# A change to a kernel

A Trainium2 kernel in raw Bass. Each change is traced through the code before it is run; then its result is given, and at the end why.

## The inputs

From the reference program:

~~~python
kernel_name = 'mk_gnn_resnorm_d2_gnn_r16_25a2c8'
~~~

The reference program's inputs, by name, type and shape:

~~~text
x: float32 [3125, 256]
src: int32 [103125]
dst: int32 [103125]
L0_gnn_Wq: float32 [256, 256]
L0_gnn_bq: float32 [256]
L0_gnn_Wk: float32 [256, 256]
L0_gnn_bk: float32 [256]
L0_gnn_Wv: float32 [256, 256]
L0_gnn_bv: float32 [256]
L0_gnn_Wp: float32 [256, 256]
L0_gnn_bp: float32 [256]
L0_gnn_ln_g: float32 [256]
L0_gnn_ln_b: float32 [256]
L0_gnn_W1: float32 [1024, 256]
L0_gnn_b1: float32 [1024]
L0_gnn_W2: float32 [256, 1024]
L0_gnn_b2: float32 [256]
L1_gnn_W_s: float32 [256, 256]
L1_gnn_W_t: float32 [256, 256]
L1_gnn_W_attn: float32 [1, 256]
L1_gnn_W_fc: float32 [256, 256]
L1_gnn_b_fc: float32 [256]
~~~

## The kernel

This version passes the check below. Parts that the changes do not touch are left out, as marked.

~~~python
from contextlib import ExitStack
import numpy as np
import concourse.bass as bass
from concourse import mybir
ALU = mybir.AluOpType
ACT = mybir.ActivationFunctionType
AX = mybir.AxisListType.X
F32 = mybir.dt.float32
BF16 = mybir.dt.bfloat16
I32 = mybir.dt.int32
P = 128
N_NODES = 3125
C = 256
H = 8
HD = C // H
FF = 4 * C
KC = C // P
NF = FF // P
E_DRAWN = 50000
N_EDGES = 2 * E_DRAWN + N_NODES
W = -(-N_NODES // P)
NP = W * P
FAKE = NP - 1
T = -(-N_EDGES // P)
TB = -(-T // P)
TPAD = TB * P
G = 12
PAIRS = G // 2
RING = 3
HALVES = PAIRS // RING
R = 2 * RING
CW = C + 2
DT = 13
WCOLS = 5
NB = 5
EPS = 1e-5
SLOPE = 0.2
CLIP = 10.0 * float(HD) ** 0.5
SCORE_SCALE = 1.0 / float(HD) ** 0.5
FAR = 3.0e38
SPREAD = 60.0
assert T % DT == 0 and W % NB == 0 and TPAD >= T + 2 * G and PAIRS == RING * HALVES
def build(nc, io):
    ctx = ExitStack()
    with ctx:
        def sb(name, shape, dt=F32):
            return ctx.enter_context(nc.sbuf_tensor("sb_" + name, shape, dt))
        def psum(name, shape, dt=F32):
            return ctx.enter_context(nc.psum_tensor("ps_" + name, shape, dt))
        def sem(name):
            return ctx.enter_context(nc.semaphore(name))
        def dram(name, shape, dt=F32):
            return nc.dram_tensor(name, shape, dt, kind="Internal").ap()
# ... lines 54 to 103 left out
        wtab = sb("wtab", [1, WCOLS * W], I32)
# ... lines 105 to 156 left out
        split_v = sem("split_v")
        q_ready = sem("q_ready")
        gathered = [[sem(f"gathered{L}_{j}") for j in range(G)] for L in range(3)]
        idx_in = [[sem(f"idx_in{L}_{p}") for p in range(PAIRS)] for L in range(3)]
        pool_seen = sem("pool_seen")
        slots_free = [sem(f"slots_free{L}") for L in range(3)]
        drow_in = [sem(f"drow_in{L}") for L in range(2)]
        far = [sem(f"far{L}") for L in range(2)]
        far_e = sem("far_e")
        iotaw_set = sem("iotaw_set")
        hot_t = [sem(f"hot_t{L}") for L in range(2)]
        hot = [sem(f"hot{L}") for L in (0, 1)]
        expd = [sem(f"expd{L}") for L in range(2)]
        dgs = sem("dgs")
        mul1 = sem("mul1")
        red1 = sem("red1")
        clp1 = sem("clp1")
        exp1 = sem("exp1")
        msg1 = sem("msg1")
        summed = sem("summed")
        opened = [sem(f"opened{L}") for L in (0, 1)]
        nd = sem("nd")
        xw_in = sem("xw_in")
        nv = sem("nv")
        na = sem("na")
        nt = sem("nt")
        npl = sem("npl")
        proj_stored = sem("proj_stored")
        t_ready = sem("t_ready")
        zs = sem("zs")
        ev = sem("ev")
        ea = sem("ea")
        ep = sem("ep")
        slow_flag = sem("slow_flag")
        sv = sem("sv")
        slow_max = sem("slow_max")
        slow_all = sem("slow_all")
# ... lines 194 to 197 left out
        dsplit = sem("dsplit")
        sp_seen, act_seen = sem("sp_seen"), sem("act_seen")
        dve_seen = sem("dve_seen")
        feat_stored = sem("feat_stored")
# ... lines 202 to 205 left out
        CONSTS = [
# ... lines 207 to 220 left out
        GRAPH = [(src_i[:], io["src"]), (dst_i[:], io["dst"]), (dst_rows, io["dst_r"].rearrange("(b p) e -> p b e", p=P))]
        CONST_ALL = 16 * len(CONSTS)
        GRAPH_ALL = 16 * len(GRAPH)
        def window(eng, w):
            most = -(-T // G) + 1
            first = eng.value_load(wtab[0:1, bass.ds(w * WCOLS, 1)], min_val=0, max_val=T - 1)
            groups = eng.value_load(wtab[0:1, bass.ds(w * WCOLS + 1, 1)], min_val=2, max_val=most)
            before = eng.value_load(wtab[0:1, bass.ds(w * WCOLS + 2, 1)], min_val=0, max_val=W * most)
            return first, groups, before
        def last_group(eng, w):
            return eng.value_load(wtab[0:1, bass.ds(w * WCOLS + 3, 1)], min_val=0, max_val=W * (-(-T // G) + 1))
        def next_first(eng, w):
            return eng.value_load(wtab[0:1, bass.ds(w * WCOLS + 4, 1)], min_val=0, max_val=T - 1)
        def first_tile(first, k):
            return nc.s_assert_within(first + k * G, 0, T - 1 + G, skip_runtime_bounds_check_because="a window's groups start at its tiles, which are below T, but for one group of padding")
        def flight(p):
            return 2 * (p % RING), 2 * (p % RING) + 1
        def places(p):
            return slice(2 * (p % RING), 2 * (p % RING) + 2)
        def flat(ap):
            return ap.rearrange("p o c -> p (o c)")
        def steps(names):
            return {n: i + 1 for i, n in enumerate(names)}
        def batch_steps(names):
            out, n = {}, 0
            for name in names:
                if name.endswith("*"):
                    for i in range(NB):
                        n += 1
                        out[name[:-1], i] = n
                else:
                    n += 1
                    out[name] = n
            return out, n
        NVS, NV = batch_steps(["load", "xm*", "st0*", "mv0*", "rs0", "h*", "xs*", "st1*", "mv1*", "rs1", "x1*", "dot*"])
        NAS, NA = batch_steps(["aggT*", "sqrt0", "hT*", "hid*", "sqrt1", "x1T*", "rows*"])
        NTS, NT = batch_steps(["aggT*", "y*", "hT*", "hid0", "hid1", "mlp0", "hid2", "mlp1", "hid3", "mlp2", "hid4", "mlp3", "mlp4",
                               "x1T*", "proj*"])
        NPS, NPL = batch_steps(["xbp", "xr", "xrb", "x1"])
        NDS = steps(["den0", "den1", "den2", "agg"])
        ND = len(NDS)
        GVS = steps(["agg", "y0", "y1", "st", "mv", "rs", "out"])
        GV = len(GVS)
        GAS = steps(["aggT", "sqrt"])
        GA = len(GAS)
        GTS = steps(["aggT", "y"])
        GT = len(GTS)
        FVS = steps(["d75", "den0", "den1", "den2", "feat"])
# ... lines 269 to 278 left out
        def _(sp):
# ... lines 280 to 290 left out
            def group_tables(L, with_rows):
                def indices(tile, p):
                    sp.dma_start(idx[:, 2 * p:2 * p + 2], io["src"][:, bass.ds(tile + 2 * p, 2)]).then_inc(idx_in[L][p], 16)
                def load_rows(u, t0):
                    sp.wait_ge(far[L], u + 1)
                    sp.sem_inc(sp_seen, 1)
                    sp.dma_start(drow[:].rearrange("p j e -> p (j e)"),
                                 io["dst_r"][bass.ds(t0, R), :].rearrange("j e -> (j e)").partition_broadcast(P)).then_inc(drow_in[L], 16)
                def next_indices(v, tile, h):
                    for p in range(h * RING, (h + 1) * RING):
                        sp.wait_ge(gathered[L][2 * p], v * 16 + 16)
                        sp.sem_inc(sp_seen, 1)
                        sp.wait_ge(gathered[L][2 * p + 1], v * 16 + 16)
                        sp.sem_inc(sp_seen, 1)
                        indices(tile, p)
# ... lines 306 to 317 left out
                for p in range(PAIRS):
                    indices(start, p)
                def ahead(v, this, after):
                    for h in range(HALVES):
                        if with_rows:
                            u = v * HALVES + h + 1
                            load_rows(u, this + R if h == 0 else after)
                        next_indices(v, after, h)
# ... lines 326 to 353 left out
        def _(pool):
# ... lines 355 to 359 left out
            def gathers(L, rows, width):
                with pool.Fori(0, W) as w:
                    first, groups, before = window(pool, w)
                    with pool.Fori(0, groups) as k:
                        v = pool.snap(before + k)
                        for p in range(PAIRS):
                            pool.wait_ge(idx_in[L][p], v * 16 + 16)
                            pool.wait_ge(slots_free[L], v * PAIRS + p + 1)
                            pool.sem_inc(pool_seen, 1)
                            for j in (2 * p, 2 * p + 1):
# ... lines 370 to 399 left out
        def _(pe):
            pe.wait_ge(s_const, CONST_ALL)
            with pe.Fori(0, W // NB) as it:
                for s in range(NB):
                    pe.wait_ge(xt_in[s], it * 16 + 16)
                    pe.wait_ge(qkv_out, it * (2 * NB) + (2 * (s - 2) if s >= 3 else 0) + 1)
                    b = 2 * (s % 3)
                    for k in range(KC):
# ... lines 408 to 410 left out
                    mm.then_inc(xt_used, 1)
            pe.wait_ge(wtab_done, 1)
            def expand(L, width, w, v, p):
                pe.wait_ge(hot_t[L], v * PAIRS + p + 2)
                if L == 0:
                    pe.wait_ge(mul1, v * PAIRS + p + 1)
                else:
                    pe.wait_ge(slots_free[1], v * PAIRS + p + 1 + PAIRS - RING)
                for j in flight(p):
                    for a in range(3):
                        mm = pe.matmul(px[:, j, 0:width], onehot_t[:, j, :], flat(parts[:, bass.ds(w, 1), a, 0:width]),
                                       start=(a == 0), stop=(a == 2))
                mm.then_inc(expd[L], 1)
            def open_window(L, width, w):
                pe.wait_ge(opened[L], w + 1)
                pe.matmul(pa[:, 0:width], zeros[:, 0:P], zeros[:, P:P + width], start=True, stop=True, skip_group_check=True)
            def sum_pair(v, p):
                pe.wait_ge(hot[0], v * PAIRS + p + 2)
                pe.wait_ge(msg1, v * PAIRS + p + 1)
                for j in flight(p):
                    mm = pe.matmul(pa[:, 0:C + H], onehot[:, j, :], msg[:, j, :], start=False, stop=True, skip_group_check=True)
                mm.then_inc(summed, 1)
            pe.wait_ge(q_ready, 1)
            with pe.Fori(0, W) as w:
                first, groups, before = window(pe, w)
                expand(0, C, w, before, 0)
                expand(0, C, w, before, 1)
                open_window(0, C + H, w)
                with pe.Fori(0, groups - 1) as k:
                    v = pe.snap(before + k)
                    for p in range(PAIRS):
                        expand(0, C, w, *((v, p + 2) if p + 2 < PAIRS else (v + 1, p + 2 - PAIRS)))
                        sum_pair(v, p)
                v = last_group(pe, w)
                for p in range(PAIRS):
                    if p + 2 < PAIRS:
                        expand(0, C, w, v, p + 2)
                    sum_pair(v, p)
            def transposed(bank, rows_s):
                for c in range(KC):
                    mm = pe.transpose(bank[:, c * P:(c + 1) * P], rows_s[:, c * P:(c + 1) * P], ident[:])
                mm.then_inc(nt, 1)
            with pe.Fori(0, W // NB) as it:
                def after_act(name, s=None):
                    pe.wait_ge(na, it * NA + NAS[name if s is None else (name, s)])
                def after_dve(name, s=None):
                    pe.wait_ge(nv, it * NV + NVS[name if s is None else (name, s)] + 1)
                after_dve("load")
                for s in range(NB):
                    if s >= 2:
                        after_act("aggT", s - 2)
                    transposed(tbank[s % 2], hn[:, s])
                for s in range(NB):
                    after_act("aggT", s)
                    if s >= 2:
                        after_dve("xm", s - 2)
                    for c in range(KC):
# ... lines 468 to 474 left out
                def mlp_in(s):
                    after_act("hT", s)
                    if s >= 2:
                        after_act("hid", s - 2)
                    for f in range(NF):
                        for c in range(KC):
                            mm = pe.matmul(px[:, 2 * (s % 2) + f // 4, (f % 4) * P:(f % 4 + 1) * P], w1[:, c, f * P:(f + 1) * P],
                                           tr[:, s, c, :], start=(c == 0), stop=(c == KC - 1))
                    mm.then_inc(nt, 1)
                def mlp_out(s):
                    after_act("hid", s)
                    if s >= 2:
                        after_dve("xs", s - 2)
                    for f in range(NF):
                        mm = pe.matmul(px[:, 4 + s % 2, 0:C], hid[:, s % 2, f, :], w2[:, f, :], start=(f == 0), stop=(f == NF - 1))
                    mm.then_inc(nt, 1)
# ... lines 491 to 508 left out
            with pe.Fori(0, W) as w:
                first, groups, before = window(pe, w)
                with pe.Fori(0, groups) as k:
                    v = pe.snap(before + k)
                    for p in range(PAIRS):
                        expand(1, CW, w, v, p)
            pe.wait_ge(ea, 1)
            pe.matmul(pn[0:3 * W, 0:P], zeros[:, 0:3 * W], zeros[:, P:2 * P], start=True, stop=True, skip_group_check=True)
            with pe.Fori(0, T // DT // 2) as it:
                for b in range(2):
                    pe.wait_ge(dv, it * 10 + 5 * b + 5)
                    for j in range(DT):
                        mm = pe.matmul(pn[0:3 * W, 0:P], hi_ex[:, b, j].rearrange("p a n -> p (a n)"), lo_hot[:, b, j, :],
                                       start=False, stop=True, skip_group_check=True)
                    mm.then_inc(dpe, 1)
            pe.wait_ge(fv, FVS["d75"])
            pe.matmul(pn[:, P:P + W], d75[:], pick[:], start=True, stop=True).then_inc(fpe, 1)
            with pe.Fori(0, W) as w:
                first, groups, before = window(pe, w)
                open_window(1, C, w)
                with pe.Fori(0, groups) as k:
                    v = pe.snap(before + k)
                    for p in range(PAIRS):
                        pe.wait_ge(hot[1], v * PAIRS + p + 1)
                        for i in (0, 1):
                            j = 2 * p + i
                            pe.wait_ge(gathered[2][j], v * 16 + 16)
                            mm = pe.matmul(pa[:, 0:C], onehot[:, flight(p)[i], :], gat[2][:, j, 0:C], start=False, stop=True, skip_group_check=True)
                        mm.then_inc(slots_free[2], 1)
                pe.wait_ge(gv, w * GV + GVS["agg"])
                for c in range(KC):
                    mm = pe.transpose(pn[:, c * P:(c + 1) * P], agg[:, c * P:(c + 1) * P], ident[:])
                mm.then_inc(gt, 1)
                pe.wait_ge(ga, w * GA + GAS["aggT"])
                for c in range(KC):
                    mm = pe.matmul(pn[:, C:2 * C], tr[:, 0, c, :], wfc[:, c, :], start=(c == 0), stop=(c == KC - 1))
                mm.then_inc(gt, 1)
        @block.scalar
        def _(act):
            for s in range(NB):
                act.sem_inc(kv_stored[s], 1)
            with act.Fori(0, W // NB) as it:
                for s in range(NB):
                    act.wait_ge(kv_row_ready, it * NB + s + 1)
                    act.dma_start(kv_rows[bass.ds(it * (NB * P) + s * P, P), :], stage[:, s, :]).then_inc(kv_stored[s], 16)
            act.wait_ge(wtab_done, 1)
            for L in (0, 1):
                act.sem_inc(far[L], 1)
                act.sem_inc(hot_t[L], 1)
            def node_distances(L, w, u):
                act.wait_ge(drow_in[L], u * 16 + 16)
                act.wait_ge(hot_t[L], u * RING + 1)
                act.sem_inc(act_seen, 1)
                act.activation(away_t[:], drow[:], ACT.Abs, bias=nnode[:, bass.ds(w, 1)]).then_inc(far[L], 1)
            def node_onehots(L, v, p):
                if p % RING == 0:
                    act.wait_ge(far[L], v * HALVES + p // RING + 2)
                act.wait_ge(expd[L], v * PAIRS + p + 1)
                act.activation(onehot_t[:, places(p), :], away_t[:, places(p), :], ACT.Relu, bias=1.0, scale=-1.0).then_inc(hot_t[L], 1)
            def edge_distances(t0, p):
                for i, j in enumerate(flight(p)):
                    ins = act.activation(away[:, j, :], iota_w[:], ACT.Abs, bias=ndst_f[:, bass.ds(t0 + (2 * p + i), 1)])
                ins.then_inc(far_e, 1)
            def edge_onehots(v, p):
                act.wait_ge(far_e, v * PAIRS + p + 1)
                act.wait_ge(summed, v * PAIRS + p + 1)
                act.activation(onehot[:, places(p), :], away[:, places(p), :], ACT.Relu, bias=1.0, scale=-1.0).then_inc(hot[0], 1)
            def exps(v, p):
                act.wait_ge(clp1, v * PAIRS + p + 1)
                act.wait_ge(summed, v * PAIRS + p + 1)
                act.activation(msg[:, places(p), C:C + H], score[:, p % RING], ACT.Exp, scale=SCORE_SCALE).then_inc(exp1, 1)
            with act.Fori(0, W) as w:
                first, groups, before = window(act, w)
                act.wait_ge(hot[0], before * PAIRS + 1)
                act.sem_inc(act_seen, 1)
                act.activation(iota_w[:], iota[:], ACT.Identity, bias=wlo[:, bass.ds(w, 1)]).then_inc(iotaw_set, 1)
                act.wait_ge(iotaw_set, w + 1)
                t0 = first_tile(first, 0)
                node_distances(0, w, before * HALVES)
                for p in range(RING):
                    node_onehots(0, before, p)
                    edge_distances(t0, p)
                edge_onehots(before, 0)
                edge_onehots(before, 1)
                def group(v, t0, t1=None):
                    for p in range(PAIRS):
                        exps(v, p)
                        if p + RING < PAIRS or t1 is not None:
                            n_v, n_p, n_t = (v, p + RING, t0) if p + RING < PAIRS else (v + 1, p + RING - PAIRS, t1)
                            if n_p % RING == 0:
                                node_distances(0, w, n_v * HALVES + n_p // RING)
                            node_onehots(0, n_v, n_p)
                            edge_distances(n_t, n_p)
                        if p + 2 < PAIRS:
                            edge_onehots(v, p + 2)
                        elif t1 is not None:
                            edge_onehots(v + 1, p + 2 - PAIRS)
                with act.Fori(0, groups - 1) as k:
                    group(act.snap(before + k), act.snap(first_tile(first, k)), act.snap(first_tile(first, k + 1)))
                group(last_group(act, w), act.snap(first_tile(first, groups - 1)))
            with act.Fori(0, W // NB) as it:
                def after_pe(name, s=None):
                    act.wait_ge(nt, it * NT + NTS[name if s is None else (name, s)])
                def after_dve(name, s=None):
                    act.wait_ge(nv, it * NV + NVS[name if s is None else (name, s)] + 1)
                for s in range(NB):
                    after_pe("aggT", s)
                    act.copy(tr[:, s], tbank[s % 2][:, 0:C].rearrange("p (k n) -> p k n", k=KC)).then_inc(na, 1)
                after_dve("mv0", NB - 1)
                act.activation(rstd[:, 0, :], mv[:, :, 1], ACT.Sqrt, bias=eps[:, 0:1]).then_inc(na, 1)
                for s in range(NB):
                    after_pe("hT", s)
                    for c in range(KC):
                        ins = act.activation(tr[:, s, c, :], tbank[s % 2][:, c * P:(c + 1) * P], ACT.Identity, bias=lnb[:, c:c + 1], scale=lng[:, c:c + 1])
                    ins.then_inc(na, 1)
                for s in range(NB):
                    after_pe(f"hid{s}")
                    if s >= 2:
# ... lines 627 to 640 left out
            with act.Fori(0, W) as w:
                first, groups, before = window(act, w)
                with act.Fori(0, groups) as k:
                    v = act.snap(before + k)
                    for p in range(PAIRS):
                        if p % RING == 0:
                            node_distances(1, w, v * HALVES + p // RING)
                        node_onehots(1, v, p)
            act.wait_ge(ev, 6)
            act.activation(e_all[:], e_all[:], ACT.Exp, bias=shift[:, 0:1]).then_inc(ea, 1)
# ... lines 651 to 666 left out
        def _(dve):
# ... lines 668 to 678 left out
            dve.wait_ge(tables, 6)
            dve.tensor_tensor(hit[:], hit2[:, 0], hit2[:, 1], ALU.mult).then_inc(tables, 1)
            dve.wait_ge(tables, 7)
            dve.tensor_tensor(hit2[:], hit[:].unsqueeze(1).broadcast_to([P, 2, W, TB]), tcon[:, 2:4], ALU.mult).then_inc(tables, 1)
            dve.wait_ge(tables, 8)
            dve.tensor_reduce(span[:], hit2[:], AX, ALU.max).then_inc(tables, 1)
            dve.tensor_scalar(ndst_f[:], dst_i[:], -1.0, None, ALU.mult).then_inc(tables, 1)
            dve.tensor_copy(src_f[:], src_i[:]).then_inc(tables, 1)
            dve.wait_ge(tables, 10)
# ... lines 688 to 690 left out
            dve.wait_ge(tables, 13)
            dve.scalar_tensor_tensor(out=src_lob[:], in0=src_hi[:], scalar=float(-P), in1=src_f[:], op0=ALU.mult, op1=ALU.add).then_inc(tables, 1)
            dve.tensor_scalar(attn_lo[:], attn[:], SLOPE, None, ALU.mult).then_inc(tables, 1)
            dve.tensor_scalar(attn_hi[:], attn[:], 1.0 - SLOPE, None, ALU.mult).then_inc(tables, 1)
            dve.memset(e_all[:], 0.0).then_inc(tables, 1)
            dve.memset(wide[:, :, C + 1:C + 2], 1.0).then_inc(tables, 1)
# ... lines 697 to 701 left out
            def link(ins):
                nonlocal n
                n += 1
                ins.then_inc(tables, 1)
                dve.wait_ge(tables, n)
            link(dve.tensor_scalar(wf[:, 0], start, -1.0, float(TPAD), ALU.mult, ALU.add))
            link(dve.tensor_scalar(wf[:, 0], wf[:, 0], float(T - 1), None, ALU.min))
            link(dve.tensor_tensor(wf[:, 1], end, wf[:, 0], ALU.subtract))
            link(dve.tensor_scalar(wf[:, 1], wf[:, 1], float(G - 1), float(2 * G), ALU.add, ALU.max))
            link(dve.tensor_scalar(wf[:, 1], wf[:, 1], 1.0 / G, -0.5 + 0.5 / G, ALU.mult, ALU.add))
            link(dve.tensor_scalar(wf[:, 1], wf[:, 1], 8388608.0, None, ALU.add))
            link(dve.tensor_scalar(wf[:, 1], wf[:, 1], -8388608.0, None, ALU.add))
# ... lines 714 to 718 left out
            link(dve.tensor_copy(wf[:, 4, W - 1:W], wf[:, 0, W - 1:W]))
            link(dve.tensor_copy(wtab[:].rearrange("o (w a) -> o a w", a=WCOLS), wf[:]))
            dve.sem_inc(wtab_done, 1)
            dve.sem_inc(qkv_out, 1)
# ... lines 723 to 731 left out
            def split(width, base):
                m = base
                for a in range(3):
                    dve.tensor_copy(parts[:, :, a, 0:width], wide[:, :, 0:width]).then_inc(split_v, 1)
                    m += 1
                    dve.wait_ge(split_v, m)
                    if a < 2:
                        dve.tensor_tensor(wide[:, :, 0:width], wide[:, :, 0:width], parts[:, :, a, 0:width], ALU.subtract).then_inc(split_v, 1)
                        m += 1
                        dve.wait_ge(split_v, m)
                return m
            dve.wait_ge(qkv_out, 2 * W + 1)
            m = split(C, 0)
            dve.sem_inc(q_ready, 1)
            dve.sem_inc(summed, RING)
            dve.sem_inc(opened[0], 1)
            dve.sem_inc(mul1, RING)
            dve.sem_inc(slots_free[0], PAIRS)
            dve.sem_inc(slots_free[1], PAIRS)
            dve.sem_inc(expd[0], RING)
            dve.sem_inc(expd[1], RING)
            dve.sem_inc(hot[0], 1)
            dve.sem_inc(proj_stored, 1)
            def products(v, p):
                dve.wait_ge(expd[0], v * PAIRS + p + 1 + RING)
                for j in (2 * p, 2 * p + 1):
                    dve.wait_ge(gathered[0][j], v * 16 + 16)
                dve.tensor_tensor(prod[:, p % 2].rearrange("p (j c) -> p j c", j=2), px[:, places(p), 0:C],
                                  gat[0][:, 2 * p:2 * p + 2, 0:C], ALU.mult).then_inc(mul1, 1)
            def scores(v, p):
                dve.wait_ge(mul1, v * PAIRS + p + 1 + RING)
                dve.tensor_reduce(score[:, p % RING], prod[:, p % 2].rearrange("p (j h d) -> p j h d", j=2, h=H), AX, ALU.add).then_inc(red1, 1)
                dve.wait_ge(red1, v * PAIRS + p + 1)
                dve.tensor_scalar(score[:, p % RING], score[:, p % RING], CLIP, -CLIP, ALU.min, ALU.max).then_inc(clp1, 1)
            def messages(v, p):
                dve.wait_ge(exp1, v * PAIRS + p + 1)
                dve.tensor_tensor(msg[:, places(p), 0:C].rearrange("p j (h d) -> p j h d", h=H),
                                  gat[0][:, 2 * p:2 * p + 2, C:2 * C].rearrange("p j (h d) -> p j h d", h=H),
                                  msg[:, places(p), C:C + H].unsqueeze(3).broadcast_to([P, 2, H, HD]),
                                  ALU.mult).then_inc(msg1, 1)
            def freed(v, p):
                dve.wait_ge(msg1, v * PAIRS + p + 1)
                dve.sem_inc(slots_free[0], 1)
            with dve.Fori(0, W) as w:
                first, groups, before = window(dve, w)
                products(before, 0)
                scores(before, 0)
                with dve.Fori(0, groups - 1) as k:
                    v = dve.snap(before + k)
                    for p in range(PAIRS):
                        n_v, n_p = (v, p + 1) if p + 1 < PAIRS else (v + 1, 0)
                        products(n_v, n_p)
                        messages(v, p)
                        scores(n_v, n_p)
                        freed(v, p)
                v = last_group(dve, w)
                for p in range(PAIRS):
                    if p + 1 < PAIRS:
                        products(v, p + 1)
                    messages(v, p)
                    if p + 1 < PAIRS:
                        scores(v, p + 1)
                    freed(v, p)
                dve.wait_ge(summed, (before + groups) * PAIRS + RING)
                dve.tensor_scalar(den[:, 0], pa[:, C:C + H], 0.0, None, ALU.is_equal).then_inc(nd, 1)
                dve.wait_ge(nd, w * ND + NDS["den0"])
                dve.tensor_tensor(den[:, 1], den[:, 0], pa[:, C:C + H], ALU.add).then_inc(nd, 1)
                dve.wait_ge(nd, w * ND + NDS["den1"])
                dve.reciprocal(den[:, 2], den[:, 1]).then_inc(nd, 1)
                dve.wait_ge(nd, w * ND + NDS["den2"])
                dve.tensor_tensor(flat(wide[:, bass.ds(w, 1), 0:C]).rearrange("p (h d) -> p h d", h=H), pa[:, 0:C].rearrange("p (h d) -> p h d", h=H),
                                  den[:, 2].unsqueeze(2).broadcast_to([P, H, HD]), ALU.mult).then_inc(nd, 1)
                dve.wait_ge(nd, w * ND + NDS["agg"])
                dve.sem_inc(opened[0], 1)
            dve.sem_inc(nv, 1)
            dve.memset(row[:, :, C + 1:C + 2], 0.0).then_inc(split_v, 1)
            m += 1
            with dve.Fori(0, W // NB) as it:
                def at(name, s=None):
                    return it * NV + NVS[name if s is None else (name, s)] + 1
                def after_pe(name, s=None):
                    dve.wait_ge(nt, it * NT + NTS[name if s is None else (name, s)])
                dve.wait_ge(npl, it * NPL + 1)
                dve.tensor_copy(hn[:], wide[:, bass.ds(it * NB, NB), 0:C]).then_inc(nv, 1)
                dve.wait_ge(npl, it * NPL + NPS["xbp"] + 1)
                for s in range(NB):
                    after_pe("y", s)
                    dve.tensor_tensor(xm[:, s], px[:, 4 + s % 2, 0:C], xs[:, s], ALU.add).then_inc(nv, 1)
                for s in range(NB):
                    dve.wait_ge(nv, at("xm", s))
                    dve.bn_stats(stats[:, s], xm[:, s]).then_inc(nv, 1)
                for s in range(NB):
                    dve.wait_ge(nv, at("st0", s))
# ... lines 825 to 829 left out
                for s in range(NB):
                    dve.tensor_scalar(hn[:, s], xm[:, s], mv[:, s, 0:1], rstd[:, 1, s:s + 1], ALU.subtract, ALU.mult).then_inc(nv, 1)
                dve.wait_ge(npl, it * NPL + NPS["xrb"] + 1)
                for s in range(NB):
# ... lines 834 to 845 left out
                for s in range(NB):
                    dve.tensor_scalar(hn[:, s], xs[:, s], mv[:, s, 0:1], rstd[:, 1, s:s + 1], ALU.subtract, ALU.mult).then_inc(nv, 1)
                for s in range(NB):
                    dve.wait_ge(na, it * NA + NAS["rows", s])
                    dve.scalar_tensor_tensor(out=prod[:, 0, 0:C], in0=px[:, s % 4, 0:C], scalar=1.0, in1=attn_lo[:], op0=ALU.mult, op1=ALU.mult,
                                             accum_out=row[:, s, C:C + 1])
                    dve.scalar_tensor_tensor(out=prod[:, 1, 0:C], in0=px[:, s % 4, C:2 * C], scalar=1.0, in1=attn_lo[:], op0=ALU.mult, op1=ALU.mult,
                                             accum_out=flat(wide[:, bass.ds(it * NB + s, 1), C:C + 1])).then_inc(nv, 1)
                    dve.wait_ge(nv, at("dot", s))
# ... lines 855 to 857 left out
            ZSTEPS = RING + R + 4
            with dve.Fori(0, W) as w:
                first, groups, before = window(dve, w)
                with dve.Fori(0, groups) as k:
                    v = dve.snap(before + k)
                    t0 = dve.snap(first_tile(first, k))
                    for half in range(HALVES):
                        base = (v * HALVES + half) * ZSTEPS
                        def rows(p):
                            dve.wait_ge(expd[1], v * PAIRS + p + 1 + RING)
                            for j in (2 * p, 2 * p + 1):
                                dve.wait_ge(gathered[1][j], v * 16 + 16)
                            dve.tensor_tensor(zbuf[:, places(p), :], px[:, places(p), 0:CW], gat[1][:, 2 * p:2 * p + 2, :], ALU.add).then_inc(zs, 1)
                        def attend(p, count):
                            dve.wait_ge(zs, base + count)
                            dve.sem_inc(slots_free[1], 1)
                            for i, j in enumerate(flight(p)):
                                at = ((p % RING) % 2 == 0) * C
                                dve.scalar_tensor_tensor(out=prod[:, i, at:at + C], in0=zbuf[:, j, 0:C], scalar=0.0, in1=attn_hi[:],
                                                         op0=ALU.max, op1=ALU.mult, accum_out=dots[:, 0, j:j + 1]).then_inc(zs, 1)
                        p = half * RING
                        rows(p)
# ... lines 880 to 886 left out
                        dve.wait_ge(zs, base + RING + R + 1)
                        dve.tensor_tensor(dots[:, 2], dots[:, 1], zbuf[:, :, C + 1], ALU.mult).then_inc(zs, 1)
                        dve.wait_ge(zs, base + RING + R + 2)
                        some = e_all[:, bass.ds(t0 + half * R, R)]
# ... lines 891 to 896 left out
            dve.wait_ge(sv, 2)
            dve.tensor_scalar(rng[:, 1:2], dots[:, 0, 0:1], -1.0, None, ALU.mult).then_inc(ev, 1)
            dve.wait_ge(ep, 1)
            dve.tensor_tensor(dots[:, 1, 0:1], rng_all[:, 0:1], rng_all[:, 1:2], ALU.add).then_inc(ev, 1)
            dve.wait_ge(ev, 3)
            dve.tensor_scalar(slow_i[:], dots[0:1, 1, 0:1], SPREAD, None, ALU.is_gt).then_inc(ev, 1)
            dve.tensor_scalar(shift[:], rng_all[:, 0:1], -1.0, None, ALU.mult).then_inc(ev, 1)
            dve.wait_ge(ev, 5)
            dve.sem_inc(slow_flag, 1)
# ... lines 906 to 909 left out
            with dve.If_ne(slow, 0):
                dve.memset(count, 0.0).then_inc(sv, 1)
                dve.memset(m_edge, 0.0).then_inc(sv, 1)
                with dve.Fori(0, NP) as node:
                    dve.wait_ge(sv, node * 4 + 4)
                    dve.tensor_scalar(pen, src_f[:, 0:T], count, -FAR, ALU.not_equal, ALU.mult).then_inc(sv, 1)
                    dve.wait_ge(sv, node * 4 + 5)
                    dve.tensor_tensor(masked, e_all[:, 0:T], pen, ALU.add).then_inc(sv, 1)
# ... lines 918 to 925 left out
                with dve.Fori(0, NP) as node:
                    dve.wait_ge(sv, node * 3 + NP * 4 + 5)
                    dve.tensor_scalar(pen, src_f[:, 0:T], count, node_max_all[:, bass.ds(node, 1)], ALU.is_equal, ALU.mult).then_inc(sv, 1)
                    dve.wait_ge(sv, node * 3 + NP * 4 + 6)
                    dve.tensor_tensor(m_edge, m_edge, pen, ALU.add).then_inc(sv, 1)
# ... lines 931 to 948 left out
            with dve.Fori(0, T // DT // 2) as it:
                for b in range(2):
                    dve.wait_ge(dpe, it * 2 + b + 1)
                    t0 = it * (2 * DT) + b * DT
                    dve.tensor_tensor(hi_hot[:, b], iota_b[:, 0:W].unsqueeze(1).broadcast_to([P, DT, W]),
                                      src_hib[:, bass.ds(t0, DT)].unsqueeze(2).broadcast_to([P, DT, W]), ALU.is_equal).then_inc(dv, 1)
                    dve.tensor_tensor(lo_hot[:, b], iota_b[:].unsqueeze(1).broadcast_to([P, DT, P]),
                                      src_lob[:, bass.ds(t0, DT)].unsqueeze(2).broadcast_to([P, DT, P]), ALU.is_equal).then_inc(dv, 1)
                    dve.wait_ge(dv, it * 10 + 5 * b + 1)
                    for a in range(3):
                        dve.tensor_tensor(hi_ex[:, b, :, a, :], hi_hot[:, b],
                                          e_parts[:, a, bass.ds(t0, DT)].unsqueeze(2).broadcast_to([P, DT, W]), ALU.mult).then_inc(dv, 1)
            dve.wait_ge(dpe, T // DT + 2)
            dve.tensor_copy(d75[:], pn[0:3 * W, 0:P]).then_inc(fv, 1)
# ... lines 963 to 968 left out
            dve.wait_ge(fv, 4)
            dve.tensor_tensor(feats, x1[:], denom[:, 2].unsqueeze(2).broadcast_to([P, W, C]), ALU.mult).then_inc(fv, 1)
            dve.sem_inc(opened[1], 1)
            dve.sem_inc(slots_free[2], PAIRS)
            with dve.Fori(0, W) as w:
                first, groups, before = window(dve, w)
                with dve.Fori(0, groups) as k:
                    v = dve.snap(before + k)
                    t0 = first_tile(first, k)
                    dve.tensor_scalar(dst_g[:], ndst_f[:, bass.ds(t0, G)], -1.0, wlo[:, bass.ds(w, 1)], ALU.mult, ALU.subtract).then_inc(dgs, 1)
                    dve.tensor_copy(ex_g[:], e_all[:, bass.ds(t0, G)]).then_inc(dgs, 1)
                    dve.wait_ge(dgs, v * 2 + 2)
                    for p in range(PAIRS):
                        dve.wait_ge(slots_free[2], v * PAIRS + p + 1 + PAIRS - RING)
                        for i in (0, 1):
                            j = 2 * p + i
                            ins = dve.tensor_scalar(onehot[:, flight(p)[i], :], iota[:], dst_g[:, j:j + 1], ex_g[:, j:j + 1], ALU.is_equal, ALU.mult)
                        ins.then_inc(hot[1], 1)
                    dve.wait_ge(hot[1], v * PAIRS + PAIRS)
                dve.wait_ge(slots_free[2], (before + groups) * PAIRS + PAIRS)
                def at(name):
                    return w * GV + GVS[name]
# ... lines 991 to 1005 left out
                dve.wait_ge(out_stored, w * 16 + 1)
                dve.tensor_scalar(hn[:, 0], xm[:, 0], mv[:, 0, 0:1], rstd[:, 1, 0:1], ALU.subtract, ALU.mult).then_inc(gv, 1)
INPUTS = ["src", "dst", "dst_r", "x", "xt", "wqkv", "bqkv", "wp", "bp", "lng", "lnb", "w1", "b1", "w2", "b2",
          "wst", "attn", "wfc", "bfc", "c_iota", "c_ident", "c_wlo", "c_nnode", "c_pick", "c_tcon"]
def shape_constants():
    window = np.arange(W, dtype=np.float32) * P
# ... lines 1012 to 1018 left out
    return {
# ... lines 1020 to 1023 left out
        "c_pick": np.tile(np.eye(W, dtype=np.float32), (3, 1)),
        "c_tcon": grid,
    }
def kernel(x, src, dst, L0_gnn_Wq, L0_gnn_bq, L0_gnn_Wk, L0_gnn_bk, L0_gnn_Wv, L0_gnn_bv, L0_gnn_Wp, L0_gnn_bp,
# ... lines 1028 to 1034 left out
    def edges(e):
        out = np.full((TPAD * P,), FAKE, e.dtype)
        out[:N_EDGES] = e
        return out.reshape(TPAD, P)
    def columns(v):
        return v.reshape(-1, P).T
# ... lines 1041 to 1054 left out
    io = {k: nc.dram_tensor(f"in_{k}", arrays[f"in_{k}"].shape, mybir.dt.from_np(arrays[f"in_{k}"].dtype), kind="ExternalInput").ap()
          for k in INPUTS}
    io["out"] = nc.dram_tensor("out", (N_NODES, C), F32, kind="ExternalOutput").ap()
# ... lines 1058 to 1060 left out
~~~

## The check

Each version is built for the chip and then run in the instruction-level simulator with its race detector on. The run must end, and the outputs must be finite and agree with the reference within bounds. A version can fail by a data race, a semaphore race, a deadlock, NaN or inf, wrong values, a read of memory that it has not written, or a refusal by the build. The simulator fills memory that was never written with NaN and refuses most reads of bytes that still belong to an earlier tile.

## Change 1, to the kernel above

~~~diff
--- before.py
+++ after.py
@@ -172,7 +172,6 @@
         red1 = sem("red1")
         clp1 = sem("clp1")
         exp1 = sem("exp1")
-        msg1 = sem("msg1")
         summed = sem("summed")
         opened = [sem(f"opened{L}") for L in (0, 1)]
         nd = sem("nd")
@@ -426,16 +425,13 @@
                 pe.matmul(pa[:, 0:width], zeros[:, 0:P], zeros[:, P:P + width], start=True, stop=True, skip_group_check=True)
             def sum_pair(v, p):
                 pe.wait_ge(hot[0], v * PAIRS + p + 2)
-                pe.wait_ge(msg1, v * PAIRS + p + 1)
+                pe.wait_ge(slots_free[0], v * PAIRS + p + 1 + PAIRS)
                 for j in flight(p):
                     mm = pe.matmul(pa[:, 0:C + H], onehot[:, j, :], msg[:, j, :], start=False, stop=True, skip_group_check=True)
                 mm.then_inc(summed, 1)
-            pe.wait_ge(q_ready, 1)
-            with pe.Fori(0, W) as w:
+            def visits(w, last=False):
+                open_window(0, C + H, w)
                 first, groups, before = window(pe, w)
-                expand(0, C, w, before, 0)
-                expand(0, C, w, before, 1)
-                open_window(0, C + H, w)
                 with pe.Fori(0, groups - 1) as k:
                     v = pe.snap(before + k)
                     for p in range(PAIRS):
@@ -445,7 +441,15 @@
                 for p in range(PAIRS):
                     if p + 2 < PAIRS:
                         expand(0, C, w, v, p + 2)
+                    elif not last:
+                        expand(0, C, w + 1, v + 1, p + 2 - PAIRS)
                     sum_pair(v, p)
+            pe.wait_ge(q_ready, 1)
+            expand(0, C, 0, 0, 0)
+            expand(0, C, 0, 0, 1)
+            with pe.Fori(0, W - 1) as w:
+                visits(w)
+            visits(W - 1, last=True)
             def transposed(bank, rows_s):
                 for c in range(KC):
                     mm = pe.transpose(bank[:, c * P:(c + 1) * P], rows_s[:, c * P:(c + 1) * P], ident[:])
@@ -577,35 +581,61 @@
                 act.wait_ge(clp1, v * PAIRS + p + 1)
                 act.wait_ge(summed, v * PAIRS + p + 1)
                 act.activation(msg[:, places(p), C:C + H], score[:, p % RING], ACT.Exp, scale=SCORE_SCALE).then_inc(exp1, 1)
-            with act.Fori(0, W) as w:
-                first, groups, before = window(act, w)
-                act.wait_ge(hot[0], before * PAIRS + 1)
-                act.sem_inc(act_seen, 1)
+            def window_nodes(w, v):
+                if v is not None:
+                    act.wait_ge(hot[0], (v + 1) * PAIRS + 1)
+                    act.sem_inc(act_seen, 1)
                 act.activation(iota_w[:], iota[:], ACT.Identity, bias=wlo[:, bass.ds(w, 1)]).then_inc(iotaw_set, 1)
                 act.wait_ge(iotaw_set, w + 1)
-                t0 = first_tile(first, 0)
-                node_distances(0, w, before * HALVES)
-                for p in range(RING):
-                    node_onehots(0, before, p)
-                    edge_distances(t0, p)
-                edge_onehots(before, 0)
-                edge_onehots(before, 1)
-                def group(v, t0, t1=None):
+            def visits(w, last=False):
+                first, groups, before = window(act, w)
+                with act.Fori(0, groups - 1) as k:
+                    v = act.snap(before + k)
+                    t0, t1 = act.snap(first_tile(first, k)), act.snap(first_tile(first, k + 1))
                     for p in range(PAIRS):
                         exps(v, p)
-                        if p + RING < PAIRS or t1 is not None:
-                            n_v, n_p, n_t = (v, p + RING, t0) if p + RING < PAIRS else (v + 1, p + RING - PAIRS, t1)
-                            if n_p % RING == 0:
-                                node_distances(0, w, n_v * HALVES + n_p // RING)
-                            node_onehots(0, n_v, n_p)
-                            edge_distances(n_t, n_p)
-                        if p + 2 < PAIRS:
-                            edge_onehots(v, p + 2)
-                        elif t1 is not None:
-                            edge_onehots(v + 1, p + 2 - PAIRS)
-                with act.Fori(0, groups - 1) as k:
-                    group(act.snap(before + k), act.snap(first_tile(first, k)), act.snap(first_tile(first, k + 1)))
-                group(last_group(act, w), act.snap(first_tile(first, groups - 1)))
+                        n_v, n_p, n_t = (v, p + RING, t0) if p + RING < PAIRS else (v + 1, p + RING - PAIRS, t1)
+                        if n_p % RING == 0:
+                            node_distances(0, w, n_v * HALVES + n_p // RING)
+                        node_onehots(0, n_v, n_p)
+                        edge_distances(n_t, n_p)
+                        edge_onehots(*((v, p + 2) if p + 2 < PAIRS else (v + 1, p + 2 - PAIRS)))
+                v = last_group(act, w)
+                t0 = act.snap(first_tile(first, groups - 1))
+                for p in range(PAIRS):
+                    exps(v, p)
+                    if p + RING < PAIRS:
+                        if p == 0:
+                            node_distances(0, w, v * HALVES + 1)
+                        node_onehots(0, v, p + RING)
+                        edge_distances(t0, p + RING)
+                    if p + 2 < PAIRS:
+                        edge_onehots(v, p + 2)
+                    if not last and p == 3:
+                        t1 = next_first(act, w)
+                        node_distances(0, w + 1, (v + 1) * HALVES)
+                        node_onehots(0, v + 1, 0)
+                    if not last and p == 4:
+                        window_nodes(w + 1, v)
+                        edge_distances(t1, 0)
+                        node_onehots(0, v + 1, 1)
+                        edge_distances(t1, 1)
+                        edge_onehots(v + 1, 0)
+                    if not last and p == 5:
+                        node_onehots(0, v + 1, 2)
+                        edge_distances(t1, 2)
+                        edge_onehots(v + 1, 1)
+            window_nodes(0, None)
+            node_distances(0, 0, 0)
+            t0 = act.value_load(wtab[0:1, 0:1], min_val=0, max_val=T - 1)
+            for p in range(RING):
+                node_onehots(0, 0, p)
+                edge_distances(t0, p)
+            edge_onehots(0, 0)
+            edge_onehots(0, 1)
+            with act.Fori(0, W - 1) as w:
+                visits(w)
+            visits(W - 1, last=True)
             with act.Fori(0, W // NB) as it:
                 def after_pe(name, s=None):
                     act.wait_ge(nt, it * NT + NTS[name if s is None else (name, s)])
@@ -768,14 +798,9 @@
                 dve.tensor_tensor(msg[:, places(p), 0:C].rearrange("p j (h d) -> p j h d", h=H),
                                   gat[0][:, 2 * p:2 * p + 2, C:2 * C].rearrange("p j (h d) -> p j h d", h=H),
                                   msg[:, places(p), C:C + H].unsqueeze(3).broadcast_to([P, 2, H, HD]),
-                                  ALU.mult).then_inc(msg1, 1)
-            def freed(v, p):
-                dve.wait_ge(msg1, v * PAIRS + p + 1)
-                dve.sem_inc(slots_free[0], 1)
-            with dve.Fori(0, W) as w:
+                                  ALU.mult).then_inc(slots_free[0], 1)
+            def visits(w, last=False):
                 first, groups, before = window(dve, w)
-                products(before, 0)
-                scores(before, 0)
                 with dve.Fori(0, groups - 1) as k:
                     v = dve.snap(before + k)
                     for p in range(PAIRS):
@@ -783,16 +808,16 @@
                         products(n_v, n_p)
                         messages(v, p)
                         scores(n_v, n_p)
-                        freed(v, p)
                 v = last_group(dve, w)
                 for p in range(PAIRS):
-                    if p + 1 < PAIRS:
-                        products(v, p + 1)
+                    n_v, n_p = (v, p + 1) if p + 1 < PAIRS else (v + 1, 0)
+                    ahead = p + 1 < PAIRS or not last
+                    if ahead:
+                        products(n_v, n_p)
                     messages(v, p)
-                    if p + 1 < PAIRS:
-                        scores(v, p + 1)
-                    freed(v, p)
-                dve.wait_ge(summed, (before + groups) * PAIRS + RING)
+                    if ahead:
+                        scores(n_v, n_p)
+                dve.wait_ge(summed, (v + 1) * PAIRS + RING)
                 dve.tensor_scalar(den[:, 0], pa[:, C:C + H], 0.0, None, ALU.is_equal).then_inc(nd, 1)
                 dve.wait_ge(nd, w * ND + NDS["den0"])
                 dve.tensor_tensor(den[:, 1], den[:, 0], pa[:, C:C + H], ALU.add).then_inc(nd, 1)
@@ -803,6 +828,11 @@
                                   den[:, 2].unsqueeze(2).broadcast_to([P, H, HD]), ALU.mult).then_inc(nd, 1)
                 dve.wait_ge(nd, w * ND + NDS["agg"])
                 dve.sem_inc(opened[0], 1)
+            products(0, 0)
+            scores(0, 0)
+            with dve.Fori(0, W - 1) as w:
+                visits(w)
+            visits(W - 1, last=True)
             dve.sem_inc(nv, 1)
             dve.memset(row[:, :, C + 1:C + 2], 0.0).then_inc(split_v, 1)
             m += 1
~~~

### Trace

1. Hunks in order.
- Semaphore `msg1` is removed.
- PE `sum_pair` waits on `slots_free[0]` with an extra `PAIRS`. `open_window` moves to the head of `visits`. The first two expands of window w+1 (`parts`, `onehot_t`, `px`) move into the last group of w.
- The last window is peeled on PE, ACT and DVE.
- ACT: `window_nodes` (`iota_w`, `iotaw_set`), `node_distances` (`drow`, `away_t`), `node_onehots` (`onehot_t`), `edge_distances` (`away`) and `edge_onehots` (`onehot`) for the next window move to p = 3, 4, 5 of the last group.
- DVE: `messages` increments `slots_free[0]` directly and `freed` is gone. `products` and `scores` of pair (v+1, 0) run before window w is closed (`prod`, `score`, `px`, `gat[0]`).

2. Does `slots_free[0]` count as `msg1` did? DVE seeds 6, and each `messages` adds 1. After messages(v,p) the value is 6+6v+p+1. PE waits for `v * PAIRS + p + 1 + PAIRS`, the same number. For v=0, p=0 that is 7, which the seed of 6 cannot meet. Pool waits for 6v+p+1: at v=1, p=0 that is 7, so messages(0,0) is complete and the V half of slots 0 and 1 has been read. The K half was read by products(0,0), which is ordered before it through `mul1`, `clp1` and `exp1`. All increments come from DVE, and the seed precedes them as it does for `mul1`. The printed lines hold no other use of `msg1`.

3. ACT, last group of w, call it v. Take v=4, so pairs 24..29 and next group v+1=5.
 At p=3 `node_distances(0, w + 1, 10)` waits `hot_t[0] >= 31`. The seed is 1, and node_onehots 0..29 give 31; the last was issued at p=2. `away_t` is therefore free.
 It also waits `drow_in[0] >= 176`, load u=10. SP issues that load in `ahead(4)` at h=1, after `far[0] >= 11` (distances 0..9; number 9 is issued by ACT at p=0) and after the gathers of pairs 24..26. None of these needs anything later on ACT.
 `node_onehots(0, 5, 0)` waits `far[0] >= 12`: 1+11 distances, correct. It waits `expd[0] >= 31`: seed 3 plus 28 expands, so expand(4,3), the last reader of places 0, is done.

4. p=4: may `iota_w` be rewritten? `window_nodes(w+1, v)` waits `hot[0] >= 31`. Seed 1 plus onehots 0..29 makes 31. edge_onehots(4,5) was issued at p=3 and itself waited `far_e >= 30`, so every distance that reads the old `iota_w` has completed. The new write is followed by `iotaw_set >= w + 2`. Window 0 gave 1 and each following one adds 1, so for w=0 the wait is 2 and two increments exist. The same wait on 31 frees all three places of `away`, so the distances at p=4 and p=5 overwrite nothing live.

5. `edge_onehots(5, 0)` waits `far_e >= 31`, issued just before, and `summed >= 31`: seed 3 plus 28, so sum_pair(4,3), the last reader of `onehot` places 0, is done. `edge_onehots(5, 1)` at p=5 needs 32, sum_pair(4,4). `node_onehots(5,1)` needs expand(4,4), and (5,2) needs expand(4,5). These are the correct ring predecessors.

6. Is there a cycle among the engines? PE in the last group runs:
- expand(4,2), sum 0
- expand(4,3), sum 1
- expand(4,4), sum 2
- expand(4,5), sum 3
- expand(5,0), sum 4
- expand(5,1), sum 5

 expand(5,0) waits `hot_t >= 32`, which ACT gives at p=3, and `mul1 >= 31`, products(4,3). ACT at p=3 needs only expand(4,3) and clp1(4,3). expand(5,1) waits `hot_t >= 33`, given at ACT p=4 after `hot[0] >= 31`; that needs edge_onehots(4,5), which needs `summed >= 30`, sum_pair(4,2), earlier on PE.
 ACT p=4 then needs sum_pair(4,3), which PE reaches before expand(5,0). ACT p=5 needs clp1(4,5), which needs products(4,5) and expand(4,5); it needs sum_pair(4,4) only for its last onehot. sum_pair(4,4) needs messages(4,4), after exps(4,4), which ACT issued at the head of p=4. On DVE, messages(4,4) follows products(4,5), not products(5,0). No edge points back.

7. DVE at p=5: `products(5, 0)` waits `expd[0] >= 34`, that is expand(5,0), and `gathered[0][0] >= 96`, group 5. Pool issues that after `slots_free[0] >= 31`, messages(4,0). The index rows come from SP after the gathers of group 4. It writes `prod[:, 0]`, whose last reader, scores(4,4), was waited through `red1`. `score[:, 0]` was last read by exps(4,3). scores(5,0) follows messages(4,5), which waited `exp1 >= 30`, so that read is over.

8. Window close. DVE waits `summed >= (v+1)*6+3`, 33 for v=4: seed 3 plus 30. Column 3 must be `before + groups - 1`; its build is left out, but the old ACT, PE and DVE code used `last_group` as exactly that index. PE has no matmul into `pa` between sum_pair(4,5) and `open_window`, which waits `opened[0] >= w + 2` for window w+1, incremented after DVE's reads. The early expands write `px[:, j]` in other banks than `pa`: `px` rows hold 512 fp32, a 2 KiB bank each. DVE's reads of `pa` therefore meet no TensorE write there.

9. Does the DVE write into `wide[w]` disturb expand w+1? Expand reads `parts`, filled by `split` before `q_ready`; the window writes only `wide`. Index w+1 reaches at most W-1 = 24, since the loop stops at 23.

10. Next window, k=0, p=0: exps(before,0), then distances for half 1 wait `hot_t >= (2*before+1)*3+1`, met by onehot (before,2) from the earlier p=5. PE expands pair 2 and DVE starts at products(before,1). No pair is repeated or skipped. The last window omits the extra work on all three engines, so final counts match the old totals and layer 1 begins as before.

11. Start-up. The old ACT wait `hot[0] >= 1` at w=0 is gone. Who orders `iota`, `wlo` and `ndst_f`? ACT waits `wtab_done >= 1`, which DVE raises after its linked table chain; that chain counts `ndst_f` and reads the constant `tcon`. DVE's own constant wait is left out. PE waits the single `s_const` for `CONST_ALL`, and a reader of `tcon` has to do the same for a shared counter. `away_t` and `iota_w` are now written before DVE ends its q split, with `onehot_t` still gated by the `expd[0]` seed. `edge_distances` for pair 0 follows `node_onehots(0,0,0)` in order, but `away_t` and `iota_w` are not gated. Whether either shares bytes with a setup buffer is in the left-out allocations; nothing printed shows such a view.

12. `next_first` gives t1 at most T-1, and `t1 + 5` stays below TPAD, which is at least T+24. Constant indices with `bass.ds` give plain slices. ACT's same-engine read-after-write pairs all carry waits: `iotaw_set`, `far`, `far_e`. The Trainium skill's VectorE page demands such a semaphore, and the new DVE order keeps `mul1`, `red1` and `exp1`.

13. Weighing: every carried-over count closes. The riskiest new access is the rewrite of `iota_w` inside the last group, closed by `act.wait_ge(hot[0], (v + 1) * PAIRS + 1)`. The remaining doubt is the ungated first writes of `iota_w` and `away_t` in step 11. The forecast is a pass.

Verdict before the run: it passes the check (chance of passing: 82 in 100).

### Result

The version failed with a semaphore race.

~~~text
SemaphoreRace: PE (I-1776) waits for semaphore $186 hot0 >= 2, which can be met by DVE (I-4453) (incremented it to 1), Activation (I-3022) (incremented it to 2) and also by Activation (I-3022) (incremented it to 2), Activation (I-3025) (incremented it to 3): on hardware the wait may pass after either.
~~~

## Trying a fix

The message's PE wait, `hot0 >= 2`, is `sum_pair(0, 0)`. It should count DVE's seed `dve.sem_inc(hot[0], 1)` (I-4453) and `edge_onehots(0, 0)` (I-3022). I-3025 is then `edge_onehots(0, 1)`. Those onehots wait on `summed`, and their predecessors on `expd[0]`; DVE seeds both before `hot[0]`. ACT can therefore add 1 twice before the seed, giving 2 without it. The old loop began with `act.wait_ge(hot[0], before * PAIRS + 1)`, which is 1 at window 0; `window_nodes(0, None)` skips it. A repair must order the seed before ACT's first increment. Passing -1 gives `(-1 + 1) * PAIRS + 1`, that same wait, and also holds back the first writes of `iota_w` and `away_t`. The other printed seeds checked are ordered.

~~~diff
--- before.py
+++ after.py
@@ -626,5 +626,5 @@
                         edge_distances(t1, 2)
                         edge_onehots(v + 1, 1)
-            window_nodes(0, None)
+            window_nodes(0, -1)
             node_distances(0, 0, 0)
             t0 = act.value_load(wtab[0:1, 0:1], min_val=0, max_val=T - 1)
~~~

ACT now passes `hot[0] >= 1` only on DVE's seed, since its own increments come later, so PE's count of 2 has one source. No deadlock should follow: the seed needs `qkv_out` and the split, whose ACT work comes earlier, as in the passing kernel. `act_seen` gains one increment, returning to the old total. The `summed`, `expd[0]` and `slots_free[0]` counts still close. The remaining risk is a second fault hidden at a window boundary. Chance of passing: 88 in 100.

The patched version passed the check.

The run confirms that the restored wait removes the reported race and that no other fault shows in the check; the patched version was not run on a chip. It cures the fault and keeps the overlap between windows. It gives up the early start of `iota_w` and `node_distances` in window 0: a wait just before the first `edge_onehots(0, 0)` would order the seed too. That the seed needs only earlier ACT work rests partly on left-out lines. The try's "must order the seed before ACT's first increment" asks too much: for PE's count of 2 it is enough that the seed comes before `edge_onehots(0, 1)`, the first increment which that count leaves out.

## Why change 1 failed

The rule is that of a wait for at least a count: an increment that it does not count races only when it is ordered neither after the wait nor after the increments that it counts. PE's wait counts the seed of `hot[0]` and `edge_onehots(0, 0)`; `edge_onehots(0, 1)`, which it does not count, was ordered after neither the wait nor the seed. Until the change, ACT's wait at the head of window 0 put the seed before every onehot.

On a chip the race appears harmless (not run). A value n needs at least n - 1 ACT increments, the Trainium skill's PSUM page calls ScalarE's queue strict FIFO, and engine-attached updates fire on completion. A late seed only delays a waiter, so only the checker objects.

The trace in hindsight. Step 11 went wrong. It wrote "The old ACT wait `hot[0] >= 1` at w=0 is gone" and then asked only which data the wait had ordered, not which increment. Step 2 had asked the right question of `slots_free[0]`, whose increments all come from DVE; `hot[0]` has two sources and was not asked it.

Step 4 took "Seed 1 plus onehots" as a plain sum, which serves for the late wait it examined, and step 13 let every carried-over count close. Reading the seed block in order, beside the `expd[0]` gate of step 11 and the `summed` gate of step 5, and then evaluating `sum_pair(0, 0)` with ACT alone supplying the count, would have shown the second way to meet it.

Step 6's "ACT at p=3 needs only expand(4,3) and clp1(4,3)" left out `edge_onehots(4, 5)`, which ACT issues first and which needs `sum_pair(4, 2)`, and the row load of step 3; neither depends on `expand(5, 0)`, so its conclusion stands. Step 10's "final counts match the old totals" missed `act_seen`, which ended one short; no printed line waits on it. The ring counts in steps 3 to 7 hold on recount.

To carry over. When a change drops a wait that ordered one engine's seed before another engine's increments of the same semaphore, check for each wait on it that every increment it does not count still comes after the wait, or after all that it counts, the seed included; a correct total does not show it.
